# A change to a kernel

A Trainium2 kernel in raw Bass. Each change is traced through the code before it is run; then its result is given, and at the end why.

## The inputs

From the reference program:

~~~python
kernel_name = 'mk_metaformer_d1_conv_nhwc256_r2_9c6d52'
~~~

The reference program's inputs, by name, type and shape:

~~~text
x: float32 [1, 256, 64, 128]
L0_conv_protein_pair: float32 [1, 256, 256, 64]
L0_conv_compound_pair: float32 [1, 64, 64, 64]
L0_conv_z_mask: float32 [1, 256, 64, 1]
L0_conv_ln_w: float32 [128]
L0_conv_ln_b: float32 [128]
L0_conv_lnc_w: float32 [64]
L0_conv_lnc_b: float32 [64]
L0_conv_gate_w: float32 [128, 64]
L0_conv_gate_b: float32 [64]
L0_conv_lin_w: float32 [128, 64]
L0_conv_lin_b: float32 [64]
L0_conv_eg_w: float32 [128, 128]
L0_conv_eg_b: float32 [128]
L0_conv_as_w: float32 [64, 128]
L0_conv_as_b: float32 [128]
L0_ffn_Wr: float32 [128, 8]
L0_ffn_br: float32 [8]
L0_ffn_ln_g: float32 [8, 128]
L0_ffn_ln_b: float32 [8, 128]
L0_ffn_W1: float32 [8, 128, 512]
L0_ffn_b1: float32 [8, 512]
L0_ffn_W2: float32 [8, 512, 128]
L0_ffn_b2: float32 [8, 128]
~~~

## The kernel

This version passes the check below. Parts that the changes do not touch are left out, as marked.

~~~python
import numpy as np
import concourse.bass as bass
from concourse import mybir
from contextlib import ExitStack
f32 = mybir.dt.float32
bf16 = mybir.dt.bfloat16
ALU = mybir.AluOpType
ACT = mybir.ActivationFunctionType
AX = mybir.AxisListType
P = 128
NP, NC, E, C = 256, 64, 128, 64
IC = NP // P
TG = 4
GROUPS = IC * NC // TG
# ... lines 15 to 31 stand in the diff
BATCHES = ((0, 0, NC), (1, 0, SPLIT), (1, SPLIT, NC))
AHEAD = 7
BIG = 3.0e38
f16 = mybir.dt.float16
i32 = mybir.dt.int32
u32 = mybir.dt.uint32
def pipeline(eng, count, unroll, stages, depth=2, before=None, after=None):
    longest = max(max(lag) if isinstance(lag, tuple) else lag for lag, _ in stages)
    peel = -(-(longest + depth) // unroll)
    def step(n, u, top):
        for lag, stage in stages:
            if isinstance(lag, tuple):
                at_work = [not isinstance(n, int) or 0 <= n - l < top for l in lag]
                if any(at_work):
                    stage(n, u, at_work)
                continue
            if isinstance(n, int) and not 0 <= n - lag < top:
                continue
            stage(n - lag, (u - lag) % unroll)
    for n in range(peel * unroll):
        if before and n % unroll == 0:
            before(n)
        step(n, n % unroll, count)
    if after:
        assert after[0] >= count - 1
    with eng.Fori(peel, count // unroll) as t:
        if before:
            before(t * unroll)
        for u in range(unroll):
            step(t * unroll + u, u, count)
    if after and after[0] == count - 1:
        after[1]()
    for n in range(count, count + longest):
        if before and n % unroll == 0:
            before(n)
# ... lines 67 to 72 stand in the diff
            eng.wait_ge(sem, base)
# ... lines 74 to 80 stand in the diff
        def sem(name):
            return ctx.enter_context(nc.semaphore(name))
        PPb = sb("PPb", [P, P, IC * C])
# ... lines 84 to 88 left out
        rows = sb("rows", [P, NC, ROW])
        xr = rows[:, :, :].rearrange("p j r -> p (j r)")[:, 0:8 * TG * E].rearrange("p (s t e) -> p s t e", s=8, t=TG)
        work = sb("work", [P, 5632])
# ... lines 92 to 116 left out
        ones3 = sb("ones3", [3, P], bf16)
        ident = sb("ident", [P, P])
        K8 = sb("K8", [P, NE])
# ... lines 120 to 122 left out
        brow = ABTf[0:1, 1024:1408].bitcast(bf16).rearrange("p (r n) -> p r n", r=3)
        brow2 = ABTf[0:1, 1408:1792].bitcast(bf16).rearrange("p (r n) -> p r n", r=3)
# ... lines 125 to 162 stand in the diff
        W1s = flat[:, 8192:12288].rearrange("p (e h) -> p e h", e=NE)
        W2s = flat[:, 12288:16384].rearrange("p (e k d) -> p e k d", e=NE, k=HC)
        b1r = CPz[0:1, :, :].rearrange("p c j -> p (c j)")
# ... lines 166 to 190 stand in the diff
            "w_loaded v_setup p_setup t_setup b3_dma cp_loaded cp_done "
# ... lines 192 to 194 left out
            "x1T_psum x1T_copied x1_kept logit_psum logit_done "
# ... lines 196 to 202 stand in the diff
        g_loaded = [sem(f"g_loaded{u}") for u in range(4)]
        pp_loaded = [sem(f"pp_loaded{u}") for u in range(IC)]
# ... lines 205 to 212 stand in the diff
        block = ctx.enter_context(nc.Block())
        x3 = x.rearrange("o (p h) j e -> (o h) p j e", p=P)
        g4 = g_dram.rearrange("p (n q) -> p n q", n=GROUPS)
        NW = 17
        out_rows = out.rearrange("o i j e -> (o i j) e")
        @block.sync
        def _(sp):
# ... lines 220 to 235 left out
            def pp_piece(h, n):
                sp.dma_start(PPb[:, bass.ds(n * 8, 8), :], ppv[:, h, bass.ds(n * 8, 8), :]).then_inc(pp_loaded[h], 16)
            xg = x3.rearrange("h p (n t) e -> h p n (t e)", t=TG)
            cpv = cp.rearrange("o j k c -> k (o j) c")
            def load_x(n, u):
                wait_reuse(sp, s.x_norm, n, 8)
                wait_reuse(sp, s.x_norm2, n, 8)
                sp.dma_start(xr[:, u, :, :].rearrange("p t e -> p (t e)"),
                             xg[bass.ds(n // GH, 1), :, bass.ds(n % GH, 1), :].rearrange("h p n q -> p (h n q)")).then_inc(x_loaded[u], 16)
                if u % 2:
                    pp_piece(0, n // 2)
                if u % 4 == 0:
                    for q in range(2):
# ... lines 249 to 255 stand in the diff
                        sp.wait_ge(g_stored[v], 16 * (GROUPS // 4))
                else:
                    sp.wait_ge(s.tail_done, 1)
                sp.wait_ge(s.blk_done, 8 * (h + 1))
                def load_gates(n, u):
                    wait_reuse(sp, s.x1_kept, n, 4, GH * h)
                    wait_reuse(sp, s.x1T_psum, n, 4, GH * h)
                    sp.dma_start(gr[:, u, :, :].rearrange("p t e -> p (t e)"),
                                 g4[:, bass.ds(n + GH * h, 1), :].rearrange("p a q -> p (a q)")).then_inc(g_loaded[u], 16)
                    sp.dma_start(xk[:, u, :, :].rearrange("p t e -> p (t e)"),
                                 xg[h:h + 1, :, bass.ds(n, 1), :].rearrange("h p n q -> p (h n q)")).then_inc(g_loaded[u], 16)
# ... lines 267 to 270 left out
            sp.dma_start(W1s, W1.rearrange("e d h -> d e h")).then_inc(fw_loaded, 16)
            sp.dma_start(W2s, W2.rearrange("e (k p) d -> p e k d", p=P)).then_inc(fw_loaded, 16)
            sp.dma_start(b1r, b1.rearrange("(o e) d -> o (e d)", o=1)).then_inc(fw_loaded, 16)
# ... lines 274 to 311 stand in the diff
            pool.memset(meanw[:, :], 1.0 / P).then_inc(s.p_setup, 1)
            pool.memset(run[:, :], 0.0).then_inc(s.p_setup, 1)
            pool.wait_ge(s.p_setup, 11)
            pool.affine_select(out=ident[:, :], in_=ident[:, :], compare_op=ALU.not_equal, fill=1.0,
                               base=0, pattern=[[-1, P]], channel_multiplier=1).then_inc(s.p_setup, 1)
            pool.tensor_copy(K8[:, :], K8i).then_inc(s.p_setup, 1)
            pool.tensor_copy(IG[:, :], IGi[:, :]).then_inc(s.p_setup, 1)
            pool.tensor_copy(tau[:, :], taui[:, :]).then_inc(s.p_setup, 1)
            pool.affine_select(out=tri[:, :], in_=tri[:, :], compare_op=ALU.is_ge, fill=0.0,
                               base=-1, pattern=[[1, P]], channel_multiplier=-1).then_inc(s.p_setup, 1)
# ... lines 322 to 335 left out
            for h in range(IC):
# ... lines 337 to 362 left out
                else:
# ... lines 364 to 368 left out
                    for i in range(STEPS):
# ... lines 370 to 374 left out
                        if i >= GH:
# ... lines 376 to 405 stand in the diff
            for r in range(3):
                act.dma_start(zb3[r:r + 1, :], brow[:, r, :]).then_inc(s.b3_dma, 16)
                act.dma_start(ab3[r:r + 1, :], brow2[:, r, :]).then_inc(s.b3_dma, 16)
            def norm_x(n, u):
# ... lines 410 to 412 left out
                for t in (2, 3):
                    i = act.activation(zh[:, g, t, :], xr[:, u, t, :], ACT.Identity, bias=shift[:, w, g, t - 2:t - 1],
                                       scale=rs2[:, w, g * TG + t:g * TG + t + 1])
# ... lines 416 to 439 left out
            for h in range(IC):
# ... lines 441 to 475 left out
                def weights(b):
                    _, j0, j1 = BATCHES[b]
# ... lines 478 to 485 left out
                if h:
# ... lines 487 to 492 left out
                    act.activation(gbT, ps[7][:, 0:2 * NE], ACT.Copy).then_inc(s.gb_kept, 1)
                    act.wait_ge(s.gb_kept, 1)
                    for e in range(NE):
                        a = act.activation(Am[:, e, :], ident[:, :], ACT.Identity, bias=gbT[:, NE + e:NE + e + 1], scale=gbT[:, e:e + 1])
                    a.then_inc(s.am_done, 1)
                weights(2 * h)
# ... lines 499 to 516 stand in the diff
            dve.memset(asz[:, :, :], 0.0).then_inc(s.v_setup, 1)
# ... lines 518 to 526 left out
            dve.tensor_tensor(rowv[:, 3, 0:E], ps[1][0:1, 0:E], rowv[:, 1, 0:E], ALU.add).then_inc(s.v_setup, 1)
# ... lines 528 to 589 left out
            dve.wait_ge(s.p_setup, 16)
            dve.tensor_scalar(gbM[:, 0:NE], ident[0:2 * NE, 0:NE], SCALE, None, ALU.mult)
            dve.tensor_tensor(gbM[:, NE:], ident[0:2 * NE, NE:2 * NE], ident[0:2 * NE, 0:NE], ALU.subtract).then_inc(s.gbM_step, 1)
            dve.wait_ge(s.gbM_step, 1)
# ... lines 594 to 600 stand in the diff
            def choose(b):
                h, j0, j1 = BATCHES[b]
                nj, c = j1 - j0, choices[b]
                tails = [TAIL * b]
                def tail(i):
                    i.then_inc(s.tail, 1)
                    tails[0] += 1
                    dve.wait_ge(s.tail, tails[0])
                over = lambda a, shape: a.rearrange("p (t o) -> p t o", o=1).broadcast_to(shape)
# ... lines 610 to 617 left out
                for r in range(2):
# ... lines 619 to 622 left out
                    if r == 0:
                        tail(dve.tensor_tensor(c.oh, k8, bc(c.m12[:, S1, :]), ALU.is_equal))
                        tail(dve.scalar_tensor_tensor(L[:, j0:j1, :], c.oh, -BIG, L[:, j0:j1, :], ALU.mult, ALU.add))
                dve.tensor_tensor(c.m12[:, DL, :], c.m12[:, M2, :], c.m12[:, M1, :], ALU.subtract)
# ... lines 627 to 641 stand in the diff
                tail(dve.tensor_copy(tot[:, :], c.rank[:, :, nj - 1:nj].rearrange("p g o -> p (g o)")))
                dve.tensor_scalar(c.base, IG[:, :], float(CAP), -1.0, ALU.mult, ALU.add)
                sh, dv = (rows[:, j0:j1, q:q + 1].rearrange("p j o -> p (j o)") for q in (SH, RS))
                tail(dve.tensor_tensor(sh, sh, dv, ALU.mult))
                dve.tensor_tensor(c.base, c.base, run[:, :], ALU.add)
# ... lines 647 to 662 stand in the diff
                dve.tensor_scalar(rows[:, j0:j1, WLO:WHI + 1], rows[:, j0:j1, WLO:WHI + 1], 1.0 / SCALE, None, ALU.mult).then_inc(s.tail_done, 1)
            for h in range(IC):
                dve.wait_ge(s.blk_copied, 8 * h + 8)
                g0 = GH * h
# ... lines 667 to 702 left out
                def deviations(i, u, at_work):
# ... lines 704 to 707 left out
                    if at_work[1]:
                        at = bass.ds((i - X1LAG - 1) * TG, TG)
# ... lines 710 to 720 left out
                def gate_b(n, u4):
                    dve.wait_ge(s.as_done, n + (1 + g0))
# ... lines 723 to 725 left out
                    dve.wait_ge(s.as_mul, n + (1 + g0))
                    dve.tensor_tensor(gr[:, u4, :, :], gr[:, u4, :, :], xk[:, u4, :, :], ALU.add).then_inc(s.x1_done, 1)
# ... lines 728 to 731 left out
            def step(i):
# ... lines 733 to 770 stand in the diff
                i = dve.scalar_tensor_tensor(W2h[:, e, 1, :, :], W2s[:, e, :, :], SCALE, W2h[:, e, 0, :, :], ALU.mult, ALU.subtract)
# ... lines 772 to 776 left out
            for r in range(3):
                fstep(dve.tensor_copy(b2p[:, r, :], b2s))
# ... lines 779 to 812 stand in the diff
            pe.wait_ge(s.p_setup, 16)
# ... lines 814 to 832 left out
                i.then_inc(s.proj_done, 1)
# ... lines 834 to 842 stand in the diff
                        pe.wait_ge(s.blk_done, 8 * h)
# ... lines 844 to 873 left out
                g0 = GH * h
# ... lines 875 to 895 left out
                def logit(n, u):
                    pe.wait_ge(s.x1T_copied, n + (1 + g0))
                    wait_reuse(pe, s.logit_done, n, 1, g0)
# ... lines 899 to 906 left out
                    pe.wait_ge(s.gb_kept, 1)
# ... lines 908 to 915 stand in the diff
                if e >= 4:
                    pe.wait_ge(s.f_step, 2 + e - 4)
                pe.matmul(ps[e % 4][:, :], Am[:, e, :], W1s[:, e, :], start=True, stop=False)
                pe.matmul(ps[e % 4][:, :], mean16, b1r[:, e * H:(e + 1) * H], start=False, stop=True).then_inc(s.ft_setup, 1)
# ... lines 920 to 972 stand in the diff
    nc = bacc.Bacc("TRN2", target_bir_lowering=False, num_devices=1)
    arrays, args = {}, []
    for name in INS:
# ... lines 976 to 987 stand in the diff
    + ["L0_ffn_" + n for n in "Wr br ln_g ln_b W1 b1 W2 b2".split()]
~~~

## The check

Each version is built for the chip and then run in the instruction-level simulator with its race detector on. The run must end, and the outputs must be finite and agree with the reference within bounds. A version can fail by a data race, a semaphore race, a deadlock, NaN or inf, wrong values, a read of memory that it has not written, or a refusal by the build. The simulator fills memory that was never written with NaN and refuses most reads of bytes that still belong to an earlier tile. The race detector takes semaphore waits and drains, with what follows from them, as order. Queue order serves between TensorE's matmuls and transposes, except in the row-tile case below; on another engine it does not order a compute instruction's write after an earlier compute instruction's read, whatever the distance. It also counts as data races, when nothing orders them, two engines on one PSUM bank and 32-partition quadrant, reads included; two matmuls from different row tiles of one tiling mode into one bank and quadrant; and two Pool instructions in which different Q7 cores both read or both write the same 16 partitions, the cores being counted from each operand's start partition. A wait on an engine's compute instruction covers its earlier compute instructions. Most reads of SBUF or PSUM bytes last written under another tensor's name are refused, padding included.

## Change 1, to the kernel above

~~~diff
--- before.py
+++ after.py
@@ -15,17 +15,19 @@
 GH = GROUPS // IC
 NE, D, H = 8, 128, 512
 HC = H // P
-NPAIR = NE * (NE - 1) // 2
 N = NP * NC
-RB = 2
-TR = RB * P
-CAP = N + TR
-CT = CAP // TR
-RING = 4
-TILES = -(-((N + NPAIR * (TR - 1)) // TR) // RING) * RING
+LISTS = 2
+NG = LISTS * NE
+CAP = N + P
+CT = CAP // P
+HALVES = 2
+RING = 6
+CUT = -(-((N + (NE - 1) * (P - 1)) // P) // HALVES)
+TILES = LISTS * CUT
 SCALE = 16.0
 ROW = D + 8
-R1, RS, SH, WLO, WHI, TOK = range(D, D + 6)
+ROW2 = ROW + D
+R1, RS, SH, WLO, WHI, TOK, POS = range(D, D + 7)
 X1LAG = 4
 STEPS = GH + X1LAG
 SPLIT = 28
@@ -67,6 +69,26 @@
         step(n, n % unroll, count)
         if after and after[0] == n:
             after[1]()
+def two_lists(eng, stages, depth, before=None):
+    longest = max(lag for lag, _ in stages)
+    for second, low, high in ((0, 0, CUT), (1, CUT, TILES)):
+        def step(n, u):
+            for lag, stage in stages:
+                if not isinstance(n, int) or low <= n - lag < high:
+                    stage(n - lag, (u - lag) % RING, second)
+        def single(n0, n1):
+            for n in range(n0, n1):
+                if before and (n == n0 or n % RING == 0):
+                    before(n // RING * RING)
+                step(n, n % RING)
+        first, last = -(-(low + longest + depth) // RING), high // RING
+        single(low, first * RING)
+        with eng.Fori(first, last) as t:
+            if before:
+                before(t * RING)
+            for u in range(RING):
+                step(t * RING + u, u)
+        single(last * RING, high + longest)
 def wait_reuse(eng, sem, n, depth, base=0):
     if isinstance(n, int) and n < depth:
         if base:
@@ -74,7 +96,7 @@
         return
     eng.wait_ge(sem, n + (base - depth + 1))
 def build(nc, x, pp, cp, z_mask, ln_w, ln_b, lnc_w, lnc_b, gate_w, gate_b, lin_w, lin_b, eg_w, eg_b,
-          as_w, as_b, Wr, br, ffn_g, ffn_b, W1, b1, W2, b2, pairs, out, g_dram, row_dram):
+          as_w, as_b, Wr, br, ffn_g, ffn_b, W1, b1, W2, b2, out, g_dram, row_dram, row2_dram):
     with ExitStack() as ctx:
         def sb(name, shape, dt=f32):
             return ctx.enter_context(nc.sbuf_tensor(name, shape, dt))
@@ -125,38 +147,42 @@
         Wraw = ABTf[:, 1792:2048]
         xk = ABTf[:, 0:2048].rearrange("p (s t e) -> p s t e", s=4, t=TG)
         L = work[:, 3072:3584].rearrange("p (j e) -> p j e", e=NE)
-        M1, M2, S1, S2, DL, LT, PA, PB, PT, PID = range(10)
+        M1, M2, S1, S2, DL, LT, PA, PB, PT, PU = range(10)
         idx = sb("idx", [P, NC], u32)
-        tot = sb("tot", [P, NPAIR], bf16)
-        run = sb("run", [P, NPAIR])
-        IG = sb("IG", [P, NPAIR])
-        IGi = work[:, 5568:5568 + NPAIR].bitcast(i32)
-        pairT = sb("pairT", [P, 2, NPAIR])
+        tot = sb("tot", [P, NG], bf16)
+        run = sb("run", [P, NG])
+        IG = sb("IG", [P, NG])
+        IGi = work[:, 5568:5568 + NG].bitcast(i32)
         tri = sb("tri", [P, P], bf16)
         allone = sb("allone", [P, P], bf16)
         meanw = sb("meanw", [P, P])
-        pad = work[:, 1536:1536 + RB * ROW].rearrange("p (b r) -> p b r", b=RB)
+        pad = work[:, 2048:2048 + ROW2]
         tokid = sb("tokid", [P, IC, NC], i32)
-        tau = sb("tau", [P, 1])
-        taui = work[:, 5608:5609].bitcast(i32)
-        nti = work[:, 0:2 * NPAIR].bitcast(i32).rearrange("p (v g) -> p v g", v=2)
-        ntf = work[:, 64:64 + 8 * NPAIR].rearrange("p (v g) -> p v g", v=8)
-        Q = work[:, 320:328]
+        tau = sb("tau", [P, HALVES])
+        taui = work[:, 5608:5608 + HALVES].bitcast(i32)
+        nti = work[:, 0:2 * NG].bitcast(i32).rearrange("p (v g) -> p v g", v=2)
+        ntf = work[:, 64:64 + 3 * NG].rearrange("p (v g) -> p v g", v=3)
+        below = work[:, 128:128 + HALVES * NG].rearrange("p (b g) -> p b g", b=HALVES)
+        ends_below = work[:, 192:192 + HALVES * NG].rearrange("p (b g) -> p b g", b=HALVES)
+        NQ = HALVES * LISTS
+        group, passed, Q = work[:, 256:256 + NQ], work[:, 264:264 + NQ], work[:, 272:272 + 2 * NQ]
         gbM = sb("gbM", [2 * NE, 2 * NE])
-        TAIL, FSTEPS = 27, 15
-        first_row = work[0:1, 512:512 + P].bitcast(i32)
-        experts = work[0:1, 768:768 + 2 * P + 4].bitcast(i32).rearrange("p (n v) -> p n v", v=2)
+        TAIL, FSTEPS = 25, 15
+        first_row = work[0:1, 1024:1024 + HALVES * TILES].bitcast(i32).rearrange("p (n b) -> p n b", b=HALVES)
+        EFRONT = 3
+        EROWS = TILES + EFRONT + RING
+        experts = work[0:1, 1408:1408 + HALVES * EROWS].bitcast(i32).rearrange("p (n b) -> p n b", b=HALVES)
         class Choice:
             def __init__(self, space, nj, eqs, oh, rank, ohp, keep, m12, base):
                 def take(start, size):
                     return space[:, start:start + size]
                 self.eqs = take(eqs, NE * nj).rearrange("p (j e) -> p j e", e=NE)
                 self.oh = take(oh, NE * nj).rearrange("p (j e) -> p j e", e=NE)
-                self.rank = take(rank, NPAIR * nj).rearrange("p (g j) -> p g j", g=NPAIR)
-                self.ohp = take(ohp, NPAIR * nj // 2).bitcast(bf16).rearrange("p (g j) -> p g j", g=NPAIR)
-                self.keep = take(keep, NPAIR * nj // 2).bitcast(bf16).rearrange("p (g j) -> p g j", g=NPAIR)
+                self.rank = take(rank, NG * nj).rearrange("p (g j) -> p g j", g=NG)
+                self.ohp = take(ohp, NG * nj // 2).bitcast(bf16).rearrange("p (g j) -> p g j", g=NG)
+                self.keep = take(keep, NG * nj // 2).bitcast(bf16).rearrange("p (g j) -> p g j", g=NG)
                 self.m12 = take(m12, 10 * nj).rearrange("p (v j) -> p v j", v=10)
-                self.base = take(base, NPAIR)
+                self.base = take(base, NG)
         flat = PPb[:, :, :].rearrange("p a b -> p (a b)")
         W1h = flat[:, 0:4096].bitcast(f16).rearrange("p (e r h) -> p e r h", e=NE, r=2)
         W2h = flat[:, 4096:8192].bitcast(f16).rearrange("p (e r k d) -> p e r k d", e=NE, r=2, k=HC)
@@ -166,25 +192,22 @@
         ABf = AB[:, :, :, :].rearrange("p h c j -> p (h c j)")
         b2s = ABf[0:1, 0:NE * D]
         b2p = ABf[0:1, 1024:2560].bitcast(bf16).rearrange("p (r n) -> p r n", r=3)
-        b23 = ABf[0:3, 2560:3072].bitcast(bf16)
-        nk = NPAIR * SPLIT // 2
+        b23 = ABf[:, 2560:3072].bitcast(bf16)
+        nk = NG * SPLIT // 2
         at = 4480 + 2 * NE * SPLIT
         choices = [Choice(work, NC, 0, 512, 1024, 2816, 3712, 4608, 5376),
                    Choice(ABf, SPLIT, 4480, 4480 + NE * SPLIT, at, at + 2 * nk, at + 3 * nk, at + 4 * nk, at + 4 * nk + 10 * SPLIT),
                    Choice(work, NC - SPLIT, 0, 512, 1024, 2816, 3712, 4608, 5376)]
-        at += 4 * nk + 10 * SPLIT + NPAIR
-        choices[2].keep = ABf[:, at:at + NPAIR * (NC - SPLIT) // 2].bitcast(bf16).rearrange("p (g j) -> p g j", g=NPAIR)
+        at += 4 * nk + 10 * SPLIT + NG
+        choices[2].keep = ABf[:, at:at + NG * (NC - SPLIT) // 2].bitcast(bf16).rearrange("p (g j) -> p g j", g=NG)
         gbn = ABf[0:2 * NE, 3072:3200]
         gbT = ABf[:, 3200:3216]
         Am = ABf[:, 3328:4352].rearrange("p (e m) -> p e m", e=NE)
-        Hf = ABf[:, 0:2 * RB * H].rearrange("p (e q h) -> p e q h", e=2, q=2)
-        Hp = ABf[:, 4096:8192].bitcast(f16).rearrange("p (s r k t) -> p s r k t", s=4, r=2, k=HC)
+        Hf = ABf[:, 0:2 * H].rearrange("p (b h) -> p b h", b=HALVES)
+        Hp = ABf[:, 4608:6656].bitcast(f16).rearrange("p (s r h) -> p s r h", s=4, r=2)
         Bf = B[:, :, :].rearrange("p j c -> p (j c)")
-        Rw = Bf[:, 0:RING * RB * ROW].rearrange("p (s b r) -> p s b r", s=RING, b=RB)
-        xn = Bf[:, 1088:2112].rearrange("p (s b d) -> p s b d", s=RING, b=RB)
-        xTp = Bf[:, 2112:2624].bitcast(f16).rearrange("p (s r t) -> p s r t", s=2, r=2)
-        acc = Bf[:, 2624:3648].rearrange("p (s b d) -> p s b d", s=RING, b=RB)
-        token = Bf[:, 3648:3656].bitcast(u32).rearrange("p (s b) -> p s b", s=RING)
+        Rw = Bf[:, 0:RING * HALVES * ROW2].rearrange("p (s b r) -> p s b r", s=RING, b=HALVES)
+        xTp = Bf[:, 3200:3712].bitcast(f16).rearrange("p (s r t) -> p s r t", s=2, r=2)
         mean16 = ABf[0:1, 4352:4480]
         ps = [ctx.enter_context(nc.psum_tensor(f"ps{i}", [P, 512], f32)) for i in range(8)]
         S = {n: sem(n) for n in (
@@ -196,7 +219,7 @@
             "rs_kept tail w_given rank_psum keep_set tail_done "
             "table Q_done tbl_psum cnt_done tbl_done pads_out pad_set "
             "gbM_step f_step ft_setup gb_kept am_done w1_high w2_high b3f_dma "
-            "store_next token_kept xn_scaled xn_done xT_psum xT_hi xT_lo y_first y_done".split())}
+            "store_next b23_zero xn_done xT_psum xT_hi xT_lo".split())}
         s = type("S", (), S)
         x_loaded = [sem(f"x_loaded{u}") for u in range(8)]
         g_stored = [sem(f"g_stored{u}") for u in range(4)]
@@ -205,8 +228,8 @@
         moved = [sem(f"moved{u}") for u in range(4)]
         scattered = sem("scattered")
         fw_loaded = sem("fw_loaded")
-        h_psum, h_done = ([sem(f"{name}{q}") for q in range(4)] for name in ("h_psum", "h_done"))
-        h_high, h_parts, y_psum = ([sem(f"{name}{e}") for e in range(2)] for name in ("h_high", "h_parts", "y_psum"))
+        h_psum, h_full, h_parts, y_psum, y_done = ([sem(f"{name}{b}") for b in range(HALVES)]
+                                                   for name in ("h_psum", "h_full", "h_parts", "y_psum", "y_done"))
         r_loaded = [sem(f"r_loaded{u}") for u in range(RING)]
         o_stored = [sem(f"o_stored{u}") for u in range(RING)]
         HB = (2, 3, 6, 7)
@@ -249,7 +272,6 @@
                         sp.dma_start(CPraw[q * C:(q + 1) * C, bass.ds(n * 2, 8), :],
                                      cpv[:, bass.ds(n * 2, 8), :]).then_inc(s.cp_loaded, 16)
             pipeline(sp, GROUPS, 8, [(0, load_x)], depth=8)
-            sp.dma_start(pairT[:, :, :], pairs.rearrange("(o r) g -> o r g", o=1).broadcast_to([P, 2, NPAIR])).then_inc(s.cp_loaded, 16)
             for h in range(IC):
                 if h == 0:
                     for v in range(4):
@@ -274,38 +296,44 @@
             sp.dma_start(gbn[0:NE, :], ffn_g).then_inc(fw_loaded, 16)
             sp.dma_start(gbn[NE:, :], ffn_b).then_inc(fw_loaded, 16)
             sp.dma_start(b2s, b2.rearrange("(o e) d -> o (e d)", o=1)).then_inc(fw_loaded, 16)
-            sp.wait_ge(s.pad_set, 3)
-            sp.dma_start(row_dram[NPAIR * CAP:NPAIR * CAP + TR, :].rearrange("(p b) r -> p b r", b=RB), pad).then_inc(s.pads_out, 16)
+            sp.wait_ge(s.pad_set, 2)
+            sp.dma_start(row_dram[NE * CAP:NE * CAP + P, :], pad[:, 0:ROW]).then_inc(s.pads_out, 16)
+            sp.dma_start(row2_dram[NE * CAP:NE * CAP + P, :], pad).then_inc(s.pads_out, 16)
             sp.wait_ge(s.cnt_done, 1)
-            with sp.Fori(0, NPAIR // 4) as quad:
-                _, counts = nc.values_load_multi_w_load_instructions(nti[0:1, 1, bass.ds(quad * 4, 4)], [mybir.EngineType.SP],
-                                                                     min_val=0, max_val=N)
-                for k in range(4):
-                    sp.dma_start(row_dram[bass.ds((quad * 4 + k) * CAP + counts[k], TR), :].rearrange("(p b) r -> p b r", b=RB),
-                                 pad).then_inc(s.pads_out, 16)
+            for table, width, g0 in ((row_dram, ROW, 0), (row2_dram, ROW2, NE)):
+                for q in range(0, NE, 4):
+                    _, counts = nc.values_load_multi_w_load_instructions(nti[0:1, 1, g0 + q:g0 + q + 4], [mybir.EngineType.SP],
+                                                                         min_val=0, max_val=N)
+                    for k in range(4):
+                        sp.dma_start(table[bass.ds(counts[k] + (q + k) * CAP, P), :], pad[:, 0:width]).then_inc(s.pads_out, 16)
             sp.wait_ge(s.f_step, FSTEPS)
+            sp.wait_ge(s.b23_zero, 1)
             for r in range(3):
                 sp.dma_start(b23[r:r + 1, :], b2p[:, r, :]).then_inc(s.b3f_dma, 16)
             sp.wait_ge(s.tbl_done, 1)
             for u in range(4):
                 sp.wait_ge(moved[u], 16 * NC // 4)
             sp.wait_ge(scattered, 16 * NC)
-            sp.wait_ge(s.pads_out, 16 * (NPAIR + 1))
-            def load_tile(n, u):
+            sp.wait_ge(s.pads_out, 16 * (NG + 2))
+            def load_tile(n, u, second):
                 if not isinstance(n, int) or n >= RING:
-                    sp.wait_ge(s.y_done, n - (RING - 1))
-                first = sp.value_load(first_row[:, bass.ds(n, 1)], min_val=0, max_val=NPAIR * CT)
-                sp.dma_start(Rw[:, u, :, :].rearrange("p b r -> p (b r)"),
-                             row_dram[bass.ds(first * TR, TR), :].rearrange("(p b) r -> p (b r)", b=RB)).then_inc(r_loaded[u], 16)
-            pipeline(sp, TILES, RING, [(0, load_tile)], depth=RING)
+                    sp.wait_ge(o_stored[u], (n // RING) * (16 * HALVES))
+                if isinstance(n, int) and n == CUT:
+                    for v in range(RING):
+                        sp.wait_ge(o_stored[v], 16 * HALVES * len(range(v, CUT, RING)))
+                table, width = (row2_dram, ROW2) if second else (row_dram, ROW)
+                for b in range(HALVES):
+                    first = sp.value_load(first_row[:, bass.ds(n, 1), b], min_val=0, max_val=NE * CT)
+                    sp.dma_start(Rw[:, u, b, 0:width], table[bass.ds(first * P, P), :]).then_inc(r_loaded[u], 16)
+            two_lists(sp, [(0, load_tile)], RING)
         @block.gpsimd
         def _(pool):
             pool.memset(half[:, :], -0.5).then_inc(s.p_setup, 1)
             pool.memset(ident[:, :], 0.0).then_inc(s.p_setup, 1)
             pool.memset(ones3[:, :], 1.0).then_inc(s.p_setup, 1)
             pool.iota(K8i[:, :], pattern=[[-1, NE]], base=NE, channel_multiplier=0).then_inc(s.p_setup, 1)
-            pool.iota(IGi[:, :], pattern=[[1, NPAIR]], base=0, channel_multiplier=0).then_inc(s.p_setup, 1)
-            pool.iota(taui[:, :], pattern=[[0, 1]], base=0, channel_multiplier=1).then_inc(s.p_setup, 1)
+            pool.iota(IGi[:, :], pattern=[[0, LISTS], [1, NE]], base=0, channel_multiplier=0).then_inc(s.p_setup, 1)
+            pool.iota(taui[:, :], pattern=[[1, HALVES]], base=0, channel_multiplier=HALVES).then_inc(s.p_setup, 1)
             pool.iota(tokid[:, :, :], pattern=[[NC, IC], [1, NC]], base=0, channel_multiplier=IC * NC).then_inc(s.p_setup, 1)
             pool.memset(tri[:, :], 1.0).then_inc(s.p_setup, 1)
             pool.memset(allone[:, :], 1.0).then_inc(s.p_setup, 1)
@@ -376,30 +404,24 @@
                             scatter(TG * (i - GH), TG * (i - GH + 1))
                     scatter(TG * X1LAG, SPLIT)
                     pool.wait_ge(s.tail_done, 3)
-                    pool.memset(pad[:, :, 0:TOK], 0.0).then_inc(s.pad_set, 1)
-                    pool.memset(pad[:, :, TOK + 1:], 0.0).then_inc(s.pad_set, 1)
-                    pool.memset(pad[:, :, TOK:TOK + 1].bitcast(i32), 1 << 20).then_inc(s.pad_set, 1)
+                    pool.memset(pad[:, :], 0.0).then_inc(s.pad_set, 1)
+                    pool.wait_ge(s.pad_set, 1)
+                    pool.memset(pad[:, TOK:POS + 1].bitcast(i32), 1 << 20).then_inc(s.pad_set, 1)
                     scatter(SPLIT, NC)
             last_token = pool.to_reg(N - 1)
-            def norm_tile(n, u):
-                pool.wait_ge(r_loaded[u], (n // RING) * 16 + 16)
-                wait_reuse(pool, s.xT_psum, n, RING)
-                pool.tensor_tensor(xn[:, u, :, :], Rw[:, u, :, 0:D], Rw[:, u, :, RS:RS + 1].broadcast_to([P, RB, D]), ALU.mult).then_inc(s.xn_scaled, 1)
-                if not isinstance(n, int) or n >= RING:
-                    pool.wait_ge(o_stored[u], (n // RING) * 16 * RB)
-                pool.wait_ge(s.xn_scaled, n + 1)
-                pool.tensor_tensor(xn[:, u, :, :], xn[:, u, :, :], Rw[:, u, :, SH:SH + 1].broadcast_to([P, RB, D]), ALU.add).then_inc(s.xn_done, 1)
-                pool.tensor_copy(token[:, u, :], Rw[:, u, :, TOK:TOK + 1].rearrange("p b o -> p (b o)").bitcast(u32)).then_inc(s.token_kept, 1)
-            def store_tile(n, u):
-                pool.wait_ge(s.token_kept, n + 1)
-                pool.wait_ge(s.y_done, n + 1)
-                pool.sem_inc(s.store_next, 1)
-                for b in range(RB):
-                    pool.indirect_dma_start(out_rows, bass.IndirectOffsetOnAxis(ap=token[:, u, b:b + 1], axis=0),
-                                            acc[:, u, b, :], None, bounds_check=last_token, oob_is_err=False).then_inc(o_stored[u], 16)
-            pipeline(pool, TILES, RING, [(0, norm_tile), (3, store_tile)], depth=RING)
+            last_row = pool.to_reg(NE * CAP - 1)
+            def store_tile(n, u, second):
+                for b in range(HALVES):
+                    pool.wait_ge(y_done[b], n + 1)
+                    pool.sem_inc(s.store_next, 1)
+                    at = TOK if second else POS
+                    pool.indirect_dma_start(out_rows if second else row2_dram,
+                                            bass.IndirectOffsetOnAxis(ap=Rw[:, u, b, at:at + 1].bitcast(u32), axis=0),
+                                            Rw[:, u, b, 0:D] if second else Rw[:, u, b, :], None,
+                                            bounds_check=last_token if second else last_row, oob_is_err=False).then_inc(o_stored[u], 16)
+            two_lists(pool, [(3, store_tile)], 1)
             for u in range(RING):
-                pool.wait_ge(o_stored[u], 16 * RB * (TILES // RING))
+                pool.wait_ge(o_stored[u], 16 * HALVES * len(range(u, TILES, RING)))
         @block.scalar
         def _(act):
             act.wait_ge(s.v_setup, 12)
@@ -499,18 +521,21 @@
             for e in range(NE):
                 act.wait_ge(s.ft_setup, e + 2)
                 act.activation(W1h[:, e, 0, :], ps[e % 4][:, :], ACT.Copy).then_inc(s.w1_high, 1)
-            def xT_high(n, u):
+            def xT_high(n, u, second):
                 act.wait_ge(s.xT_psum, n + 1)
                 if not isinstance(n, int) or n >= 2:
-                    act.wait_ge(h_psum[3], n - 1)
-                act.activation(xTp[:, u % 2, 0, :], ps[u % 2][:, 0:TR], ACT.Copy).then_inc(s.xT_hi, 1)
-            def gelus(n, u, e):
-                for q in range(2):
-                    act.wait_ge(h_psum[2 * e + q], n + 1)
-                    if not isinstance(n, int) or n >= 1:
-                        act.wait_ge(h_parts[e], n)
-                    act.activation(Hf[:, e, q, :], ps[HB[2 * e + q]][:, :], ACT.Gelu, scale=1.0 / SCALE).then_inc(h_done[2 * e + q], 1)
-            pipeline(act, TILES, RING, [(0, xT_high), (1, lambda n, u: gelus(n, u, 0)), (1, lambda n, u: gelus(n, u, 1))])
+                    act.wait_ge(h_psum[1], n - 1)
+                act.activation(xTp[:, u % 2, 0, :], ps[u % 2][:, 0:HALVES * P], ACT.Copy).then_inc(s.xT_hi, 1)
+            def gelus(n, u, b):
+                hs = 2 * (u % 2) + b
+                act.wait_ge(h_psum[b], n + 1)
+                if not isinstance(n, int) or n >= 2:
+                    act.wait_ge(y_psum[b], n - 1)
+                act.activation(Hp[:, hs, 0, :], ps[HB[hs]][:, :], ACT.Gelu, scale=1.0 / SCALE)
+                if not isinstance(n, int) or n >= 1:
+                    act.wait_ge(h_parts[b], n)
+                act.activation(Hf[:, b, :], ps[HB[hs]][:, :], ACT.Gelu, scale=1.0 / SCALE).then_inc(h_full[b], 1)
+            two_lists(act, [(1, xT_high), (2, lambda n, u, second: gelus(n, u, 0)), (2, lambda n, u, second: gelus(n, u, 1))], 2)
         @block.vector
         def _(dve):
             dve.memset(CPz[:, :, :], 0.0).then_inc(s.v_setup, 1)
@@ -594,7 +619,7 @@
             dve.tensor_scalar(gbM[:, NE:], gbM[:, NE:], SCALE / D, None, ALU.mult).then_inc(s.gbM_step, 1)
             pipeline(dve, GROUPS // 2, 4, [(0, stat_x), (1, norm_x), (3, lambda q, v: ab_x(q * 2 + 1, 1)),
                                               (1, lambda q, v: norm_group(q, v, 1)), (2, lambda q, v: ab_x(q * 2, 0))])
-            dve.wait_ge(s.cp_loaded, 16 * (2 * GROUPS // 4 + 1))
+            dve.wait_ge(s.cp_loaded, 16 * (2 * GROUPS // 4))
             for q in range(2):
                 lo, hi = q * C, (q + 1) * C
                 dve.tensor_copy(CPz[lo:hi, q::2, :], CPraw[lo:hi, :, q::2].rearrange("k j c -> k c j")).then_inc(s.cp_done, 1)
@@ -627,15 +652,14 @@
                 dve.tensor_tensor(c.m12[:, PA, :], c.m12[:, S1, :], c.m12[:, S2, :], ALU.max)
                 dve.tensor_tensor(c.m12[:, PB, :], c.m12[:, S1, :], c.m12[:, S2, :], ALU.min)
                 tail(dve.tensor_tensor(c.m12[:, LT, :], c.m12[:, S1, :], c.m12[:, S2, :], ALU.is_gt))
-                dve.tensor_scalar(c.m12[:, PT, :], c.m12[:, PA, :], -0.5, 1.5, ALU.mult, ALU.add)
                 tail(dve.tensor_scalar(c.m12[:, LT, :], c.m12[:, LT, :], -2.0, 1.0, ALU.mult, ALU.add))
-                dve.tensor_tensor(c.m12[:, PT, :], c.m12[:, PT, :], c.m12[:, PA, :], ALU.mult)
                 tail(dve.tensor_tensor(c.m12[:, DL, :], c.m12[:, DL, :], c.m12[:, LT, :], ALU.mult))
-                tail(dve.tensor_tensor(c.m12[:, PID, :], c.m12[:, PT, :], c.m12[:, PB, :], ALU.subtract))
-                tail(dve.tensor_scalar(c.m12[:, PID, :], c.m12[:, PID, :], float(NPAIR - 1), None, ALU.add))
-                gj = [P, NPAIR, nj]
-                tail(dve.tensor_tensor(c.ohp, c.m12[:, PID, :].rearrange("p (o j) -> p o j", o=1).broadcast_to(gj),
-                                       over(IG[:, :], gj), ALU.is_equal))
+                gj = [P, NG, nj]
+                ej = [P, NE, nj]
+                for r in range(LISTS):
+                    i = dve.tensor_tensor(c.ohp[:, r * NE:(r + 1) * NE, :], c.m12[:, PA + r, :].rearrange("p (o j) -> p o j", o=1).broadcast_to(ej),
+                                          over(K8[:, :], ej), ALU.is_equal)
+                tail(i)
                 dve.wait_ge(s.keep_set, 2 * b + 2)
                 fl = lambda a: a.rearrange("p g j -> p (g j)")
                 tail(dve.tensor_tensor_scan(fl(c.rank), fl(c.keep), fl(c.ohp), 0.0, ALU.mult, ALU.add))
@@ -647,16 +671,17 @@
                 tail(dve.tensor_scalar(sh, sh, -1.0, 1.0, ALU.mult, ALU.add))
                 dve.wait_ge(s.rank_psum, b + 1)
                 if h == 0:
-                    dve.memset(rows[:, :, TOK + 1:], 0.0)
+                    dve.memset(rows[:, :, POS + 1:], 0.0)
                 dve.tensor_copy(rows[:, j0:j1, TOK:TOK + 1].rearrange("p j o -> p (j o)").bitcast(i32), tokid[:, h, j0:j1])
-                dve.tensor_tensor(run[:, :], run[:, :], ps[7][:, 64:64 + NPAIR], ALU.add)
-                tail(dve.tensor_tensor(c.base, c.base, ps[7][:, 0:NPAIR], ALU.add))
+                dve.tensor_tensor(run[:, :], run[:, :], ps[7][:, 64:64 + NG], ALU.add)
+                tail(dve.tensor_tensor(c.base, c.base, ps[7][:, 0:NG], ALU.add))
                 tail(dve.tensor_tensor(c.rank, c.rank, over(c.base, gj), ALU.add))
                 tail(dve.tensor_tensor(c.rank, c.rank, c.ohp, ALU.mult))
-                tail(dve.tensor_reduce(c.m12[:, PT, :], c.rank.rearrange("p g j -> p j g"), AX.X, ALU.add))
+                tail(dve.tensor_reduce(c.m12[:, PT:PT + LISTS, :], c.rank.rearrange("p (l g) j -> p l j g", l=LISTS), AX.X, ALU.add))
                 if h:
                     for u in range(4):
                         dve.wait_ge(moved[u], 16 * NC // 4)
+                dve.tensor_copy(rows[:, j0:j1, POS:POS + 1].rearrange("p j o -> p (j o)").bitcast(i32), c.m12[:, PU, :])
                 tail(dve.tensor_copy(idx[:, j0:j1], c.m12[:, PT, :]))
                 assert tails[0] == TAIL * (b + 1), tails
                 dve.wait_ge(s.w_given, b + 1)
@@ -733,38 +758,42 @@
                 i.then_inc(s.table, 1)
                 steps[0] += 1
                 dve.wait_ge(s.table, steps[0])
-            NT_, ENDS, ONES, CMP, TMP, OHG, T2 = range(7)
+            NT_, ENDS, ONES = range(3)
             dve.tensor_copy(nti[:, 1, :], run[:, :]).then_inc(s.cnt_done, 1)
             dve.memset(ntf[:, ONES, :], 1.0)
-            step(dve.tensor_scalar(ntf[:, NT_, :], run[:, :], float(TR - 1), None, ALU.add))
+            step(dve.tensor_scalar(ntf[:, NT_, :], run[:, :], float(P - 1), None, ALU.add))
+            dve.memset(ntf[:, ONES, NE:NE + 1], 0.0)
             step(dve.tensor_copy(nti[:, 0, :], ntf[:, NT_, :]))
-            step(dve.tensor_scalar(nti[:, 0, :], nti[:, 0, :], TR.bit_length() - 1, None, ALU.arith_shift_right))
+            step(dve.tensor_scalar(nti[:, 0, :], nti[:, 0, :], P.bit_length() - 1, None, ALU.arith_shift_right))
             step(dve.tensor_copy(ntf[:, NT_, :], nti[:, 0, :]))
             step(dve.tensor_tensor_scan(ntf[:, ENDS, :], ntf[:, ONES, :], ntf[:, NT_, :], 0.0, ALU.mult, ALU.add))
-            q = lambda k: Q[:, k:k + 1]
-            step(dve.tensor_scalar(ntf[:, CMP, :], ntf[:, ENDS, :], tau[:, :], None, ALU.is_le))
-            step(dve.tensor_tensor(ntf[:, TMP, :], ntf[:, CMP, :], ntf[:, ENDS, :], ALU.mult))
-            dve.tensor_reduce(q(3), ntf[:, CMP, :], AX.X, ALU.add)
-            step(dve.tensor_reduce(q(4), ntf[:, TMP, :], AX.X, ALU.max))
-            dve.tensor_scalar(ntf[:, OHG, :], IG[:, :], q(3), None, ALU.is_equal)
-            step(dve.tensor_scalar(q(0), q(3), float(CT), None, ALU.mult))
-            dve.tensor_tensor(ntf[:, TMP, :], ntf[:, OHG, :], pairT[:, 0, :], ALU.mult)
-            dve.tensor_tensor(ntf[:, T2, :], ntf[:, OHG, :], pairT[:, 1, :], ALU.mult)
-            step(dve.tensor_tensor(q(0), q(0), tau[:, :], ALU.add))
-            dve.tensor_reduce(q(1), ntf[:, TMP, :], AX.X, ALU.add)
-            dve.tensor_reduce(q(2), ntf[:, T2, :], AX.X, ALU.add)
-            step(dve.tensor_tensor(q(0), q(0), q(4), ALU.subtract))
-            step(dve.tensor_scalar(q(0), q(0), float(NPAIR * CT), None, ALU.min))
+            bg = [P, HALVES, NG]
+            ends = ntf[:, ENDS, :].rearrange("p (o g) -> p o g", o=1).broadcast_to(bg)
+            bl = lambda a: a.rearrange("p (b l) -> p b l", b=HALVES)
+            taus = tau[:, :].rearrange("p (b o) -> p b o", o=1).broadcast_to([P, HALVES, LISTS])
+            step(dve.tensor_tensor(below, ends, tau[:, :].rearrange("p (b o) -> p b o", o=1).broadcast_to(bg), ALU.is_le))
+            step(dve.tensor_tensor(ends_below, below, ends, ALU.mult))
+            dve.tensor_reduce(group, below.rearrange("p b (l g) -> p (b l) g", l=LISTS), AX.X, ALU.add)
+            step(dve.tensor_reduce(passed, ends_below.rearrange("p b (l g) -> p (b l) g", l=LISTS), AX.X, ALU.max))
+            dve.tensor_scalar(Q[:, NQ:], group, float(NE - 1), None, ALU.min)
+            dve.tensor_tensor(bl(passed), taus, bl(passed), ALU.subtract)
+            step(dve.tensor_scalar(Q[:, 0:NQ], group, float(CT), None, ALU.mult))
+            step(dve.tensor_tensor(Q[:, 0:NQ], Q[:, 0:NQ], passed, ALU.add))
+            step(dve.tensor_scalar(Q[:, 0:NQ], Q[:, 0:NQ], float(NE * CT), None, ALU.min))
             dve.sem_inc(s.Q_done, 1)
+            dve.memset(experts[:, 0:EFRONT, :], 0)
+            dve.memset(experts[:, EFRONT + TILES:, :], 0)
             dve.wait_ge(s.tbl_psum, 1)
-            dve.memset(experts[:, 0:2, :], 0)
-            dve.tensor_copy(first_row, ps[6][0:1, 0:P])
-            dve.tensor_copy(experts[:, 2:, :], ps[6][0:1, P:3 * P].rearrange("p (v n) -> p n v", v=2)).then_inc(s.tbl_done, 1)
+            for v, (table, at) in enumerate(((first_row, 0), (experts, EFRONT))):
+                i = dve.tensor_copy(table[:, at:at + TILES, :].rearrange("p (l t) b -> p l t b", l=LISTS),
+                                    ps[6 + v][0:1, :].rearrange("p (b l t) -> p l t b", b=HALVES, l=LISTS)[:, :, 0:CUT, :])
+            i.then_inc(s.tbl_done, 1)
             fs = [0]
             def fstep(i):
                 i.then_inc(s.f_step, 1)
                 fs[0] += 1
                 dve.wait_ge(s.f_step, fs[0])
+            dve.memset(ABf[:, 2560:3072], 0.0).then_inc(s.b23_zero, 1)
             dve.wait_ge(fw_loaded, 16 * 6)
             dve.wait_ge(s.w2_high, 1)
             for e in range(NE):
@@ -779,34 +808,27 @@
                 if r < 2:
                     fstep(dve.tensor_tensor(b2s, b2s, b2p[:, r, :], ALU.subtract))
             assert fs[0] == FSTEPS, fs
-            def xT_low(n, u):
+            def norm(n, u, second):
+                if second:
+                    return
+                dve.wait_ge(r_loaded[u], (n // RING) * (16 * HALVES) + 16 * HALVES)
+                for b in range(HALVES):
+                    i = dve.tensor_scalar(Rw[:, u, b, ROW:ROW2], Rw[:, u, b, 0:D], Rw[:, u, b, RS:RS + 1], Rw[:, u, b, SH:SH + 1], ALU.mult, ALU.add)
+                i.then_inc(s.xn_done, 1)
+            def xT_low(n, u, second):
                 dve.wait_ge(s.xT_hi, n + 1)
-                dve.tensor_tensor(xTp[:, u % 2, 1, :], ps[u % 2][:, 0:TR], xTp[:, u % 2, 0, :], ALU.subtract).then_inc(s.xT_lo, 1)
-            def split(n, u, e):
-                hs = (2 * u + e) % 4
-                high, low = (Hp[:, hs, r, :, :].rearrange("p k t -> p (k t)") for r in range(2))
-                full = Hf[:, e, :, :].rearrange("p q h -> p (q h)")
-                dve.wait_ge(h_done[2 * e + 1], n + 1)
-                if not isinstance(n, int) or n >= 2:
-                    dve.wait_ge(y_psum[e], n - 1)
-                dve.tensor_copy(high, full).then_inc(h_high[e], 1)
-                dve.wait_ge(h_high[e], n + 1)
-                dve.tensor_tensor(low, full, high, ALU.subtract).then_inc(h_parts[e], 1)
-            def mix(n, u, e):
-                dve.wait_ge(y_psum[e], n + 1)
-                if e == 0:
-                    if not isinstance(n, int) or n >= RING:
-                        dve.wait_ge(o_stored[u], (n // RING) * 16 * RB)
-                else:
-                    dve.wait_ge(s.y_first, n + 1)
-                for b in range(RB):
-                    i = dve.scalar_tensor_tensor(acc[:, u, b, :], ps[4 + e][:, b * D:(b + 1) * D], Rw[:, u, b, WLO + e:WLO + e + 1],
-                                                 Rw[:, u, b, 0:D] if e == 0 else acc[:, u, b, :], ALU.mult, ALU.add)
-                i.then_inc(s.y_done if e else s.y_first, 1)
-            def part(f, e):
-                return lambda n, u: f(n, u, e)
-            pipeline(dve, TILES, RING, [(0, xT_low), (1, part(split, 0)), (2, part(mix, 0)),
-                                     (1, part(split, 1)), (2, part(mix, 1))], depth=4)
+                dve.tensor_tensor(xTp[:, u % 2, 1, :], ps[u % 2][:, 0:HALVES * P], xTp[:, u % 2, 0, :], ALU.subtract).then_inc(s.xT_lo, 1)
+            def h_low(n, u, b):
+                hs = 2 * (u % 2) + b
+                dve.wait_ge(h_full[b], n + 1)
+                dve.tensor_tensor(Hp[:, hs, 1, :], Hf[:, b, :], Hp[:, hs, 0, :], ALU.subtract).then_inc(h_parts[b], 1)
+            def mix(n, u, second, b):
+                dve.wait_ge(y_psum[b], n + 1)
+                w = WHI if second else WLO
+                dve.scalar_tensor_tensor(Rw[:, u, b, 0:D], ps[4 + b][:, 0:D], Rw[:, u, b, w:w + 1], Rw[:, u, b, 0:D],
+                                         ALU.mult, ALU.add).then_inc(y_done[b], 1)
+            two_lists(dve, [(0, norm), (1, xT_low), (2, lambda n, u, second: h_low(n, u, 0)), (3, lambda n, u, second: mix(n, u, second, 0)),
+                            (2, lambda n, u, second: h_low(n, u, 1)), (3, lambda n, u, second: mix(n, u, second, 1))], 2)
         @block.tensor
         def _(pe):
             pe.wait_ge(s.w_loaded, 16 * NW)
@@ -834,9 +856,9 @@
             pipeline(pe, GROUPS, 4, [(0, zT_x), (1, proj)])
             pe.wait_ge(s.abm_done, GROUPS)
             def ranks(b):
-                pe.wait_ge(s.tail, TAIL * b + 20)
-                pe.matmul(ps[7][:, 0:NPAIR], tri[:, :], tot[:, :], start=True, stop=True)
-                pe.matmul(ps[7][:, 64:64 + NPAIR], allone[:, :], tot[:, :], start=True, stop=True).then_inc(s.rank_psum, 1)
+                pe.wait_ge(s.tail, TAIL * b + 18)
+                pe.matmul(ps[7][:, 0:NG], tri[:, :], tot[:, :], start=True, stop=True)
+                pe.matmul(ps[7][:, 64:64 + NG], allone[:, :], tot[:, :], start=True, stop=True).then_inc(s.rank_psum, 1)
             for h in range(IC):
                 for m in range(C // 2 // 4):
                     if h:
@@ -908,8 +930,8 @@
                 if h:
                     ranks(2)
             pe.wait_ge(s.Q_done, 1)
-            for k in range(3):
-                i = pe.matmul(ps[6][0:1, k * P:(k + 1) * P], Q[:, k:k + 1], ident[:, :], start=True, stop=True)
+            for k in range(2 * NQ):
+                i = pe.matmul(ps[6 + k // NQ][0:1, k % NQ * P:(k % NQ + 1) * P], Q[:, k:k + 1], ident[:, :], start=True, stop=True)
             i.then_inc(s.tbl_psum, 1)
             pe.wait_ge(s.am_done, 1)
             for e in range(NE):
@@ -920,53 +942,54 @@
             pe.wait_ge(s.f_step, FSTEPS)
             pe.wait_ge(s.b3f_dma, 48)
             pe.wait_ge(s.tbl_done, 1)
-            def xT(n, u):
-                pe.wait_ge(s.xn_done, n + 1)
-                wait_reuse(pe, s.xT_lo, n, 2)
-                for b in range(RB):
-                    i = pe.transpose(ps[u % 2][:, b * P:(b + 1) * P], xn[:, u, b, :], ident[:, :])
+            def xT(n, u, second):
+                if second:
+                    pe.wait_ge(r_loaded[u], (n // RING) * (16 * HALVES) + 16 * HALVES)
+                else:
+                    pe.wait_ge(s.xn_done, n + 1)
+                if not isinstance(n, int) or n >= 2:
+                    pe.wait_ge(s.xT_lo, n - 1)
+                for b in range(HALVES):
+                    i = pe.transpose(ps[u % 2][:, b * P:(b + 1) * P], Rw[:, u, b, ROW:ROW2], ident[:, :])
                 i.then_inc(s.xT_psum, 1)
             chosen = []
             def load_experts(n):
                 _, chosen[:] = nc.values_load_multi_w_load_instructions(
-                    experts[:, bass.ds(n, RING + 2), :].rearrange("p n v -> p (n v)"), [mybir.EngineType.PE],
+                    experts[:, bass.ds(n, RING + 1), :].rearrange("p n b -> p (n b)"), [mybir.EngineType.PE],
                     min_val=0, max_val=NE - 1,
-                    skip_runtime_bounds_check_because="each is an expert of the pairs' table, or the zero before them")
-            def up(n, u, e):
-                x_ = chosen[((u + 1) % RING + 1) * 2 + e]
+                    skip_runtime_bounds_check_because="each is an expert of the table, or the zero beside them")
+            def up(n, u, b):
+                hs = 2 * (u % 2) + b
+                x_ = chosen[((u + 2) % RING + 1) * HALVES + b]
                 pe.wait_ge(s.xT_lo, n + 1)
+                if not isinstance(n, int) or n >= 2:
+                    pe.wait_ge(h_full[b], n - 1)
                 w = lambda r, k: W1h[:, bass.ds(x_, 1), r, k * P:(k + 1) * P].rearrange("p a m -> p (a m)")
+                xt = lambda r: xTp[:, u % 2, r, b * P:(b + 1) * P]
                 for k in range(HC):
-                    q = 2 * e + k // 2
-                    if k % 2 == 0 and (not isinstance(n, int) or n >= 1):
-                        pe.wait_ge(h_done[q], n)
-                    o = ps[HB[q]][:, k % 2 * TR:(k % 2 + 1) * TR]
-                    pe.matmul(o, w(0, k), xTp[:, u % 2, 0, :], start=True, stop=False)
-                    pe.matmul(o, w(0, k), xTp[:, u % 2, 1, :], start=False, stop=False)
-                    i = pe.matmul(o, w(1, k), xTp[:, u % 2, 0, :], start=False, stop=True)
-                    if k % 2:
-                        i.then_inc(h_psum[q], 1)
-            def down(n, u, e):
-                hs = (2 * u + e) % 4
-                x_ = chosen[(u + 2) % RING * 2 + e]
-                pe.wait_ge(h_parts[e], n + 1)
+                    o = ps[HB[hs]][:, k * P:(k + 1) * P]
+                    pe.matmul(o, w(0, k), xt(0), start=True, stop=False)
+                    pe.matmul(o, w(0, k), xt(1), start=False, stop=False)
+                    i = pe.matmul(o, w(1, k), xt(0), start=False, stop=True)
+                i.then_inc(h_psum[b], 1)
+            def down(n, u, b):
+                hs = 2 * (u % 2) + b
+                x_ = chosen[(u + 3) % RING * HALVES + b]
+                pe.wait_ge(h_parts[b], n + 1)
                 if not isinstance(n, int) or n >= 1:
-                    pe.wait_ge(s.y_first if e == 0 else s.y_done, n)
-                o = lambda b: ps[4 + e][:, b * D:(b + 1) * D]
+                    pe.wait_ge(y_done[b], n)
+                o = ps[4 + b][:, 0:D]
                 w = lambda r, k: W2h[:, bass.ds(x_, 1), r, k, :].rearrange("p a d -> p (a d)")
-                hk = lambda r, k, b: Hp[:, hs, r, k, b * P:(b + 1) * P]
-                pe.matmul(ps[4 + e][:, 0:RB * D], ones3[:, :],
-                          b23[:, bass.ds(x_ * D, D)].rearrange("p (b d) -> p b d", b=1).broadcast_to([3, RB, D]), start=True, stop=False)
+                hk = lambda r, k: Hp[:, hs, r, k * P:(k + 1) * P]
+                pe.matmul(o, allone[:, :], b23[:, bass.ds(x_ * D, D)], start=True, stop=False)
                 for k in range(HC):
-                    for b in range(RB):
-                        pe.matmul(o(b), hk(0, k, b), w(0, k), start=False, stop=False)
-                        pe.matmul(o(b), hk(1, k, b), w(0, k), start=False, stop=False)
-                    for b in range(RB):
-                        i = pe.matmul(o(b), hk(0, k, b), w(1, k), start=False, stop=(k == HC - 1 and b == RB - 1))
-                i.then_inc(y_psum[e], 1)
-            def part(f, e):
-                return lambda n, u: f(n, u, e)
-            pipeline(pe, TILES, RING, [(0, xT), (1, part(up, 0)), (2, part(down, 0)), (1, part(up, 1)), (2, part(down, 1))], before=load_experts)
+                    pe.matmul(o, hk(0, k), w(0, k), start=False, stop=False)
+                    pe.matmul(o, hk(1, k), w(0, k), start=False, stop=False)
+                    i = pe.matmul(o, hk(0, k), w(1, k), start=False, stop=(k == HC - 1))
+                i.then_inc(y_psum[b], 1)
+            def part(f, b):
+                return lambda n, u, second: f(n, u, b)
+            two_lists(pe, [(1, xT), (2, part(up, 0)), (3, part(down, 0)), (2, part(up, 1)), (3, part(down, 1))], 2, before=load_experts)
 def kernel(**inputs):
     import concourse.bacc as bacc
     from concourse.bass_utils import run_bass_kernel_spmd as run
@@ -976,12 +999,11 @@
         a = np.ascontiguousarray(inputs[name])
         arrays["in_" + name] = a
         args.append(nc.dram_tensor("in_" + name, a.shape, f32, kind="ExternalInput").ap())
-    arrays["pairs"] = np.array([(a, b) for a in range(NE) for b in range(a + 1, NE)], np.float32).T.copy()
-    args.append(nc.dram_tensor("pairs", (2, NPAIR), f32, kind="ExternalInput").ap())
     out = nc.dram_tensor("out", (1, NP, NC, E), f32, kind="ExternalOutput").ap()
     g_dram = nc.dram_tensor("g_dram", (P, IC * NC * E), f32, kind="Internal").ap()
-    row_dram = nc.dram_tensor("row_dram", (NPAIR * CAP + TR, ROW), f32, kind="Internal").ap()
-    build(nc, *args, out, g_dram, row_dram)
+    row_dram = nc.dram_tensor("row_dram", (NE * CAP + P, ROW), f32, kind="Internal").ap()
+    row2_dram = nc.dram_tensor("row2_dram", (NE * CAP + P, ROW2), f32, kind="Internal").ap()
+    build(nc, *args, out, g_dram, row_dram, row2_dram)
     r = run(nc, [arrays], core_ids=[0])
     return r.results[0]["out"]
 INS = ["x"] + ["L0_conv_" + n for n in "protein_pair compound_pair z_mask ln_w ln_b lnc_w lnc_b gate_w gate_b lin_w lin_b eg_w eg_b as_w as_b".split()] \
~~~

### Trace

1. The hunks in order.
- Constants: LISTS=2, NG=16, HALVES=2, RING 4 to 6, CAP=N+P, and columns POS and ROW2.
- `two_lists` is a new loop builder.
- Allocations: tot, run, IG, tau, pad and the table views in `work`; b23, Hf and Hp in ABf; Rw and xTp in Bf.
- Semaphores: `y_done`, `h_full`, `h_psum`, `h_parts` and `y_psum` per half, plus `b23_zero`.
- SP: pads into two tables, tile loads from two tables. Pool: iotas, pad fill, store of both lists.
- ACT: xT_high, two Gelus. DVE: choice by list, tile table, norm, h_low, mix.
- PE: ranks, table matmuls into ps[6] and ps[7], xT, up, down.
- Host: `pairs` is dropped and `row2_dram` added.

2. Constants. N=16384. (16384+7·127)//128 = 17273//128 = 134, so CUT=67 and TILES=134. Are 134 slots per list enough, with eight groups? List 0 takes `PA` (the max of the codes) and list 1 takes `PB`. K8 is 8−e, so list 0 holds the lower expert and never expert 7, while list 1 never holds expert 0. Seven non-empty groups leave at most 889 padding rows, hence at most 134 tiles, and one pass has 67·2 slots. CAP=16512=129·128, so CT·P=CAP. This closes.

3. Choice steps. Tails before: LT, LT, DL, PID, PID, ohp. Now: LT, LT, DL, ohp, two fewer, so TAIL=25 and `TAIL * b + 18` match. The ohp reads of PA and PB come after the first LT tail, which covers the earlier writes. K8[g]=8−g equals the code at g=e, and the iota `[[0, LISTS], [1, NE]]` gives IG=e for both lists, so base is e·CAP−1+run. The iota output is a flat 16 against a 2×8 pattern. The element counts agree; the Trainium skill does not say whether the shape must agree too, so a small build risk stays.

4. The reduce `"p (l g) j -> p l j g"` gives [P,2,nj] into `m12[PT:PT+2]`, and PU=9=PT+1. POS is copied after that tail, and for h=1 after the `moved` waits. The memset is now `POS + 1:`, leaving column D+7, so all 136 columns are written before scatter. Positions stay below 132096, exact in fp32.

5. Choice space. The work rank ends at 1024+1024=2048, below ohp at 2816. In ABf, at=4928, nk=224, and choices[2].keep ends at 6408. The views do not collide.

6. Table. tau[p,b]=2p+b. ONES is set to 1, a step's wait passes, then ONES[8]=0, so the write order is held and the scan restarts at list 1. `group` counts ends ≤ tau and `passed` is the largest such end. With group 8, Q is at least 1032 and is clamped to NE·CT=1032, the pad block at row 132096=NE·CAP. The expert is clamped to 7. `Q[:, NQ:]` and the subtraction into `passed` precede a step whose wait covers both. Columns are k=b·2+l in ps[6] (rows) and ps[7] (experts), 512 columns each. Each start flag clears bits only, and each of these matmuls is a complete group. The copy view `"p (b l t) -> p l t b"` cut to 67 agrees.

7. Does a table matmul into ps[7] meet an earlier reader? DVE's ps[7] reads in choose(2) precede `Q_done`, on which PE waits. ACT's gbT read is followed by `gb_kept`, on which PE waits in the h loop; the exact place is partly left out. Later, up writes ps[6] and ps[7] after `tbl_done`, whose increment covers both copies.

8. Pads. SP waits for `pad_set` 2; the second memset itself waits for the first. Pads are 2+16=18 DMAs, and `NG + 2`=18. The last group's pad rows end before row 7·CAP+N+P=NE·CAP, in bounds. POS and TOK are 1<<20, above both bounds, so those rows are skipped on store.

9. `two_lists` by hand.
- PE, longest 3, depth 2. List 0: single 0–5, Fori 6–65, single 66–69. List 1: low=67, first=ceil(72/6)=12, so single 67–71, Fori 72–131, single 132–136. In Fori at 72 the oldest tile is 69, inside the list.
- SP. List 0: 0–5, 6–65, 66. List 1: 67–77, 78–131, 132–133. `n == CUT` therefore falls in a static trip, and its waits are emitted.
- ACT and Pool give the same full coverage.

10. Expert indices. `load_experts(base)` takes seven rows, tiles base−3 to base+3. Up at step position v has tile base+v−2 and index ((u+2)%6+1)=v+1, which is row base+v+1, tile base+v−2. Down has index v, tile base+v−3. At 67 the load is at 66 and v=1, so the numbering holds. The last load reads rows 132–138 of 143. The front and rear rows are zeroed.

11. Slots. A load waits for o_stored[u] ≥ 32·(n//6). Tile 67: u=1, tiles 1..61 are eleven, 11·32. r_loaded for tile 67 is 12·32, the twelfth load. Intermediate counts prove nothing for DMAs sharing a semaphore, as the Trainium skill's DMA page warns, but every wait here asks for the full sum of both halves. The final Pool waits are 23·32 for u=0,1 and 22·32 for the others, as stored.

12. Is row2 complete before list 1 reads it? SP at 67 waits for `16 * HALVES * len(range(v, CUT, RING))` on all six slots, thus every list 0 scatter. Pads landed earlier. The stored row has 0:136 loaded, 136:264 written by norm, and 0:D updated by mix, so 264 written columns. List 1 then uses `WHI`, the stored xn, and TOK.

13. Reuse of Rw. norm writes ROW:ROW2 after r_loaded(n), which follows o_stored(n−6), y_done, y_psum, up and the transpose. So the earlier PE and DMA reads are ordered. In list 1, PE waits on r_loaded itself, and mix and store inherit that through y_psum and y_done. Rw ends at 6·2·264=3168, below xTp at 3200.

14. Hidden layer. Banks HB[2(n%2)+b] are rewritten only after h_full[b] ≥ n−1, that is tile n−2, and that increment follows both Gelu reads. The Hp high write waits for y_psum ≥ n−1. Hf waits for h_parts ≥ n. h_low waits for h_full, which covers the high write too. Down waits for h_parts and y_done[b] ≥ n. xTp[n%2] waits for h_psum[1] ≥ n−1; PE issues up of half 0 first, so both are covered. The ps[0]/ps[1] readers ACT and DVE are ordered by xT_hi, then xT_lo lets PE return.

15. Can it lock? At step n, up(n−2) needs xT_lo(n−2) from step n−1. down(n−3) needs h_parts(n−3) and y_done(n−4), both from DVE step n−1. norm(n) needs store(n−6), from mix at step n−3. At the list boundary DVE, PE and ACT drain list 0 before list 1, so SP's wait is met.

16. b23. DVE zeroes all partitions of ABf 2560:3072 and increments `b23_zero`; SP waits before the three row DMAs. allone[128,128] times b23 sums three real rows and zeros. Down writes one 128-column group in its own bank, with one start. Each k group in up ends before the next start clears the bank's bits.

17. Other counts. cp_loaded loses the pairT DMA and one count. p_setup keeps 11 and 16. All waits on removed semaphores went with their increments in the printed lines.

18. Weighing. No fault was found that every schedule meets. The riskiest new access is the list 1 load of `row2_dram` behind Pool's scatters, closed by the six waits at `n == CUT`. Remaining doubts are builder checks (the flat iota output, register count for 14 loaded values) and left-out lines. The forecast is a pass.

Verdict before the run: it passes the check (chance of passing: 83 in 100).

### Result

The version passed the check. It also gave the right result on a Trainium2 chip.

## Why change 1 passed

A near version failed with a data race:

~~~text
RaceCondition: Single-core race (core 0)
WRITE(work) without proper synchronization with prior op WRITE(work) which is DVE instruction #1340, but this WRITE is only synchronized with DVE instructions through #1339.
Prior Instruction I-7133 : DVE Memset out=[dt.int32@work_set+1408:[[5632, 1], [1, 286]]] mode=Const constant=0 
Current Instruction I-7136 : DVE TensorCopy out=[dt.int32@work_set+1414:[[5632, 1], [1, 268]]] in=[dt.float32@ps7_set:[[512, 1], [128, 2], [1, 67], [256, 2]]]  update:S[tbl_done]++1
~~~

From that version to this one (the hunks that bear on the fault; 4 others are left out):

~~~diff
--- before.py
+++ after.py
@@ -785,5 +782,6 @@
             step(dve.tensor_scalar(Q[:, 0:NQ], Q[:, 0:NQ], float(NE * CT), None, ALU.min))
             dve.sem_inc(s.Q_done, 1)
-            dve.memset(experts[:, :, :], 0)
+            dve.memset(experts[:, 0:EFRONT, :], 0)
+            dve.memset(experts[:, EFRONT + TILES:, :], 0)
             dve.wait_ge(s.tbl_psum, 1)
             for v, (table, at) in enumerate(((first_row, 0), (experts, EFRONT))):
~~~

The place where the near version broke is the expert table in `work`, which the vector engine fills by memset and then by copy, with only `dve.wait_ge(s.tbl_psum, 1)` between. That wait does not cover the memsets: `Q_done`, which releases PE, is incremented before them.

In the near version `dve.memset(experts[:, :, :], 0)` writes 286 words from 1408, and the copy writes 268 words from 1414, inside that range. The message names exactly this: I-7133 and I-7136, WRITE against WRITE, synchronized only through #1339 while the memset is #1340. The rule that decides comes from the message and the stated check: queue order on this engine does not order the two writes; a wait or drain must. Whether a chip would go wrong there was not run.

Here the memsets `experts[:, 0:EFRONT, :]` and `experts[:, EFRONT + TILES:, :]` cover words 1408 to 1413 and 1682 to 1693; the copy covers 1414 to 1681. The ranges are disjoint, so no order is needed among them. `tbl_done`, incremented by the last copy, covers all these writes for PE. The four other differing hunks are not printed; the message names only the memset and the copy.

The trace in hindsight. The forecast was right. Yet the real risk was only brushed: step 10 says "The front and rear rows are zeroed" and never asks whether those memsets overlap the copy that follows without a covering wait. The recount is 6 + 268 + 12 = 286 words, without overlap. Step 18 ranked the `row2_dram` load as riskiest; its waits do close it, but the near failure lay elsewhere. Step 3's doubt about the flat iota output, and step 18's about registers, are settled by the build that ran. Step 7 rested partly on left-out lines.

To carry over. When a table is cleared and then filled by the same vector engine, compute the word ranges of the memset and the copy, and check that they are disjoint or that a wait between them covers the memset itself, not an earlier instruction.
